# A change to a kernel

A Trainium2 kernel in Tile for eight cores. Each change is traced through the code before it is run; then its result is given, and at the end why.

## The inputs

From the reference program:

~~~python
kernel_name = 'mk_seq_preln_d1_jaxref_r4_5cbb7b'
_drawn_inputs = setup_float32
def setup_float32(seed: int=0):
    np.random.seed(seed)
    _w = jnp.asarray
    def _L0_attn_setup():
        import jax, jax.numpy as jnp
        import numpy as np
        B, S, E = (2, 1024, 256)
        H = 16
        W = 64
        def _chunk3(x):
            prev = jnp.pad(x[:, :-1], ((0, 0), (1, 0), (0, 0), (0, 0), (0, 0)))
            nxt = jnp.pad(x[:, 1:], ((0, 0), (0, 1), (0, 0), (0, 0), (0, 0)))
            return jnp.stack([prev, x, nxt], axis=-1)
        key = jax.random.key(0)
        ks = jax.random.split(key, 4)
        hs = jax.random.normal(ks[0], (B, S, E), jnp.float32)
        def lin(k):
            kw, kb = jax.random.split(k)
            return (jax.random.normal(kw, (E, E), jnp.float32) * 0.02, jax.random.normal(kb, (E,), jnp.float32) * 0.02)
        Wq, bq = lin(ks[1])
        Wk, bk = lin(ks[2])
        Wv, bv = lin(ks[3])
        return {'hidden_states': hs, 'Wq': Wq, 'bq': bq, 'Wk': Wk, 'bk': bk, 'Wv': Wv, 'bv': bv}
    _L0_attn_in = _L0_attn_setup()
    def _L0_ffn_setup():
        import jax, jax.numpy as jnp
        import numpy as np
        D = 256
        H = 1024
        E = 8
        TOPK = 2
        CAP_F = 1.25
        key = jax.random.key(0)
        ks = jax.random.split(key, 6)
        sc = 0.02
        return {'x': jax.random.normal(ks[0], (4, 512, D), jnp.float32), 'Wg': jax.random.normal(ks[1], (D, E), jnp.float32) * sc, 'bg': jnp.zeros((E,), jnp.float32), 'W1': jax.random.normal(ks[2], (E, D, H), jnp.float32) * sc, 'W2': jax.random.normal(ks[3], (E, D, H), jnp.float32) * sc, 'W3': jax.random.normal(ks[4], (E, H, D), jnp.float32) * sc}
    _L0_ffn_in = _L0_ffn_setup()
    _d = {'L0_attn_hidden_states': _L0_attn_in['hidden_states'], 'L0_attn_Wq': _L0_attn_in['Wq'], 'L0_attn_bq': _L0_attn_in['bq'], 'L0_attn_Wk': _L0_attn_in['Wk'], 'L0_attn_bk': _L0_attn_in['bk'], 'L0_attn_Wv': _L0_attn_in['Wv'], 'L0_attn_bv': _L0_attn_in['bv'], 'L0_ffn_Wg': _L0_ffn_in['Wg'], 'L0_ffn_bg': _L0_ffn_in['bg'], 'L0_ffn_W1': _L0_ffn_in['W1'], 'L0_ffn_W2': _L0_ffn_in['W2'], 'L0_ffn_W3': _L0_ffn_in['W3']}
    _x0 = _d['L0_attn_hidden_states']
    _d['L0_attn_hidden_states'] = jax.random.normal(jax.random.fold_in(jax.random.key(0), 1), (32, 512, 256), dtype=_x0.dtype)
    del _x0
    return _d
def setup_float32(seed=0):
    import zlib
    import numpy as np
    out = dict(_drawn_inputs(seed))
    spreads = {'L0_ffn_bg': (0.0, 0.749)}
    factors = {'L0_attn_Wq': 8.0,
     'L0_attn_bq': 8.0,
     'L0_attn_Wk': 8.0,
     'L0_attn_bk': 200.0,
     'L0_attn_bv': 2.787,
     'L0_ffn_Wg': 3.457,
     'L0_ffn_W1': 3.033,
     'L0_ffn_W2': 3.0,
     'L0_ffn_W3': 2.999}
    for name, (base, spread) in spreads.items():
        noise = np.random.default_rng([zlib.crc32(name.encode()), seed]).standard_normal(out[name].shape)
        drawn = base * np.exp(spread * noise) if base else spread * noise
        out[name] = jnp.asarray(drawn.astype(out[name].dtype))
    for name, factor in factors.items():
        out[name] = (out[name] * factor).astype(out[name].dtype)
    return out
def setup_inputs():
    return {k: jnp.asarray(v).astype(jnp.bfloat16) for k, v in setup_float32(0).items()}
~~~

## The kernel

This version passes the check below. Parts that the changes do not touch are left out, as marked.

~~~python
from contextlib import ExitStack
from itertools import chain
import concourse.bass as bass
import concourse.tile as tile
from concourse import mybir
from concourse.libnrt import PhysicalAddress, logical_to_physical_core_id
from concourse.masks import make_identity
from concourse.replica_groups import get_dma_mask_from_physical
from concourse.kernels.custom_comms.mesh import (
    tile_mesh_alltoall_device,
)
BF = mybir.dt.bfloat16
F16 = mybir.dt.float16
F32 = mybir.dt.float32
I32 = mybir.dt.int32
U32 = mybir.dt.uint32
ALU = mybir.AluOpType
ACTF = mybir.ActivationFunctionType
AX = mybir.AxisListType
NSTEP = 4
NE = 8
CAP = 2560
EPS = 1e-5
NT = 3
NPASS = 18 - NT
ROWS = (1024, 1536, 2048)
EARLY = 256
FLOORS = {1: 0, 2: 1}
VS = 4096
RW = 1216
FIELDS = {"x": (0, 256), "cnt": (1024, 9), "hot": (1060, 16), "wt": (1124, 2), "pos": (1132, 8), "tot": (1164, 9),
          "ms": (1200, 4)}
BIG = 65536.0
DEN_LO = 1e-20
DEN_HI = 1e30
REDO = 32
GROUPS = [list(range(8))]
def input_shard_spec():
    return {}
def bc(ap, shape):
    return ap.to_broadcast(shape)
def fld(buf, name):
    at, n = FIELDS[name]
    return buf[:, at:at + 4 * n].rearrange("p (t f) -> p t f", t=4)
class K:
    def __init__(self, tc, ins, outs):
        self.tc = tc
        self.nc = tc.nc
        self.ins = ins
        self.out = outs[0]
    def consts(self, pool, psum):
        nc, ins = self.nc, self.ins
        self.ident = pool.tile([128, 128], F16, name="ident")
        make_identity(nc, self.ident[:])
        self.identb = identb = pool.tile([128, 128], BF, name="identb")
        make_identity(nc, identb[:])
        wT = []
        for i, nm in enumerate(["Wq", "Wk", "Wv"]):
            w = pool.tile([128, 2, 256], BF, name="wld", bufs=3)
            nc.scalar.dma_start(w[:], ins["L0_attn_" + nm][:, :].rearrange("(t p) d -> p t d", p=128))
            ps = psum.tile([128, 2, 256], BF, name="tp", tag="tp")
# ... lines 62 to 66 left out
            o = pool.tile([128, 2, 256], BF, name="wT" + nm)
# ... lines 68 to 73 left out
        ones = pool.tile([128, 128], F16, name="ones")
        nc.vector.memset(ones[:], 1.0)
        self.ones = ones
        self.c128 = pool.tile([128, 128], F16, name="c128")
        nc.vector.memset(self.c128[:], 1.0 / 128)
        p0 = pool.tile([128, 1], F32, name="p0")
        self.p0 = p0
        self.pi = pi = pool.tile([128, 1], I32, name="pi")
        nc.gpsimd.iota(pi[:], [[0, 1]], base=0, channel_multiplier=1)
        pb = pool.tile([128, 1], I32, name="pb")
        nc.vector.tensor_single_scalar(pb[:], pi[:], 15, ALU.bitwise_and)
        nc.vector.tensor_single_scalar(p0[:], pb[:], 0.0, ALU.is_equal)
        po = pool.tile([128, 1], I32, name="po")
        nc.vector.tensor_single_scalar(po[:], pi[:], 16, ALU.bitwise_and)
        modd = pool.tile([128, 1], F32, name="modd")
        nc.vector.tensor_single_scalar(modd[:], po[:], 0.0, ALU.not_equal)
        meven = pool.tile([128, 1], F32, name="meven")
        nc.vector.tensor_single_scalar(meven[:], po[:], 0.0, ALU.is_equal)
        self.modd, self.meven = modd, meven
        self.iota8 = pool.tile([128, 8], U32, name="iota8")
        nc.gpsimd.iota(self.iota8[:], [[1, 8]], base=0, channel_multiplier=0)
        nc.vector.tensor_single_scalar(self.base_loc[:], self.iota8[:], float(VS), ALU.mult)
        self.mhalf = pool.tile([128, 4], F32, name="mhalf")
        nc.gpsimd.memset(self.mhalf[:], -0.5)
        bq16 = pool.tile([128, 2], BF, name="bq16")
# ... lines 99 to 101 left out
        self.bq = pool.tile([128, 2], F32, name="bq")
        nc.vector.tensor_single_scalar(self.bq[:], bq16[:], 0.25, ALU.mult)
        bk16 = pool.tile([128, 2], BF, name="bk16")
# ... lines 105 to 107 left out
        self.bv = pool.tile([128, 256], BF, name="bv")
        nc.scalar.dma_start(self.bv[:], ins["L0_attn_bv"][:].unsqueeze(0).to_broadcast([128, 256]))
        self.bg = pool.tile([128, 8], BF, name="bg")
        nc.scalar.dma_start(self.bg[:], ins["L0_ffn_bg"][:].unsqueeze(0).to_broadcast([128, 8]))
        self.Wg = pool.tile([128, 2, 8], BF, name="Wg")
        nc.scalar.dma_start(self.Wg[:], ins["L0_ffn_Wg"][:, :].rearrange("(k p) e -> p k e", p=128))
        bk32 = pool.tile([128, 2], F32, name="bk32")
        nc.vector.tensor_single_scalar(bk32[:], bk16[:], -1.0, ALU.mult)
        hm = pool.tile([128, 8], F32, name="hm")
        nc.gpsimd.memset(hm[:], 1.0)
        hm2 = pool.tile([128, 8], F32, name="hm2")
        nc.gpsimd.affine_select(hm2[:], hm[:], [[-16, 8]], ALU.is_ge, 0.0, base=0, channel_multiplier=1)
        hm3 = pool.tile([128, 8], F32, name="hm3")
        nc.gpsimd.affine_select(hm3[:], hm2[:], [[16, 8]], ALU.is_ge, 0.0, base=15, channel_multiplier=-1)
        self.BKn = pool.tile([128, 2, 8], F16, name="BKn")
        for g in range(2):
            nc.vector.tensor_scalar(self.BKn[:, g, :], hm3[:], bk32[:, g:g + 1], None, ALU.mult)
        def mask(name, pattern, base, cm, op):
            m = pool.tile([128, 128], F16, name=name)
            nc.gpsimd.affine_select(m[:], ones[:], pattern, op, 0.0, base=base, channel_multiplier=cm)
            return m
# ... lines 129 to 132 left out
        self.cnt = pool.tile([128, 2], I32, name="cnt")
        nc.gpsimd.iota(self.cnt[:, 0:1], [[0, 1]], base=0, channel_multiplier=1)
        nc.gpsimd.iota(self.cnt[:, 1:2], [[0, 1]], base=127, channel_multiplier=-1)
        self.i128 = pool.tile([128, 128], I32, name="i128")
        nc.gpsimd.iota(self.i128[:], [[1, 128]], base=0, channel_multiplier=0)
        ih = pool.tile([128, 8, 3], I32, name="ih")
        nc.gpsimd.iota(ih[:], [[VS // 128, 8], [1, 3]], base=0, channel_multiplier=0)
        self.hlist = pool.tile([128, 24], F16, name="hlist")
        self.hlist0 = pool.tile([128, 24], F16, name="hlist0")
        nc.gpsimd.tensor_copy(self.hlist0[:], ih[:].rearrange("p a b -> p (a b)"))
        nc.gpsimd.tensor_copy(self.hlist[:], ih[:].rearrange("p a b -> p (a b)"))
        self.ni = pool.tile([128, 16], I32, name="ni")
        nc.gpsimd.iota(self.ni[:], [[512, 4], [16, 4]], base=0, channel_multiplier=1)
        it = pool.tile([128, NPASS], I32, name="it")
        nc.gpsimd.iota(it[:], [[1, NPASS]], base=NT, channel_multiplier=0)
        self.itile = pool.tile([128, NPASS], F32, name="itile")
        nc.gpsimd.tensor_copy(self.itile[:], it[:])
    def late_consts(self):
        nc, pool, pi, p0 = self.nc, self.cst, self.pi, self.p0
        self.npad = cf = pool.tile([128, 2], F32, name="cf")
        nc.vector.tensor_copy(cf[:], self.cnt[:])
        self.haspad = ge1 = pool.tile([128, 2], F32, name="ge1")
        nc.vector.tensor_single_scalar(ge1[:], cf[:], 63.5, ALU.is_lt)
        z1 = pool.tile([128, 2], F32, name="z1")
# ... lines 157 to 162 left out
        self.m_all0 = pool.tile([128, 128], F16, name="m_all0")
        nc.vector.tensor_scalar(self.m_all0[:], self.ones[:], p0[:], None, ALU.mult)
        yield
        self.m_pre = pool.tile([128, 128], F16, name="m_pre")
        nc.vector.tensor_scalar(self.m_pre[:], self.m_lt[:], p0[:], None, ALU.mult)
        yield
        self.floor = pool.tile([128, 2, 8], F32, name="floor")
# ... lines 170 to 172 left out
        self.iota128 = pool.tile([128, 128], F16, name="iota128")
        nc.vector.tensor_copy(self.iota128[:], self.i128[:])
        yield
        p48 = pool.tile([128, 1], I32, name="p48")
        nc.vector.tensor_single_scalar(p48[:], pi[:], 4, ALU.arith_shift_right)
        p48f = pool.tile([128, 1], F32, name="p48f")
# ... lines 179 to 181 left out
        self.nidx = pool.tile([128, 16], F32, name="nidx")
        nc.vector.tensor_scalar(self.nidx[:], self.ni[:], p48f[:], None, ALU.add)
        yield
        self.trash = pool.tile([128, 1], F32, name="trash")
        nc.vector.tensor_single_scalar(self.trash[:], pi[:], -128.0, ALU.add)
    def load_weights(self, pool, es):
        nc, ins = self.nc, self.ins
        for e in es:
            w1 = pool.tile([128, 2, 1024], BF, name=f"W1_{e}", bufs=1)
            nc.sync.dma_start(w1[:], ins["L0_ffn_W1"][e].rearrange("(k p) h -> p k h", p=128))
            w2 = pool.tile([128, 2, 1024], BF, name=f"W2_{e}", bufs=1)
            nc.sync.dma_start(w2[:], ins["L0_ffn_W2"][e].rearrange("(k p) h -> p k h", p=128))
            w3 = pool.tile([128, 8, 256], BF, name=f"W3_{e}", bufs=1)
            nc.sync.dma_start(w3[:], ins["L0_ffn_W3"][e].rearrange("(k p) d -> p k d", p=128))
            self.W1.append(w1)
            self.W2.append(w2)
            self.W3.append(w3)
    def rstd(self, pool, mv, tag):
        nc = self.nc
        ve = pool.tile([128, 4], F32, name="ve", tag=tag + "ve")
        nc.vector.tensor_single_scalar(ve[:], mv[:, :, 1], EPS, ALU.add)
        r = pool.tile([128, 4], F32, name="rs", tag=tag + "rs")
        nc.gpsimd.tensor_tensor(r[:], ve[:], self.mhalf[:], ALU.pow)
        nb = pool.tile([128, 4], F32, name="nb", tag=tag + "nb")
        nc.gpsimd.tensor_tensor(nb[:], mv[:, :, 0], r[:], ALU.mult)
        nc.gpsimd.tensor_scalar(nb[:], nb[:], -1.0, None, ALU.mult)
        return ve, r, nb
    def load_x(self, j):
        nc = self.nc
        x = self.ins["L0_attn_hidden_states"]
        xt = self.apool.tile([128, 4, 256], BF, name=f"xt{j}", bufs=1)
        nc.sync.dma_start(
            xt[:], x[bass.ds(self.pid + 8 * j, 1), :, :].rearrange("b (t p) d -> p (b t) d", p=128)
        )
        self.xt.append(xt)
    def init_vb(self, g):
        memset, Vb = self.nc.gpsimd.memset, self.Vb[g]
        memset(Vb[0:64, :, :, 17:34], 0.0)
        memset(Vb[64:128, :, :, 0:17], 0.0)
        memset(Vb[0:64, :, :, 16:17], 1.0)
        memset(Vb[64:128, :, :, 33:34], 1.0)
    def init_p(self, g):
        self.nc.gpsimd.memset(self.P[g][:, :, :, 0:64], 0.0)
        self.nc.gpsimd.memset(self.P[g][:, :, :, 448:512], 0.0)
    def norm1(self, j):
        nc, pool = self.nc, self.apool
        xt = self.xt[j]
        st = pool.tile([128, 4, 6], F32, name="st")
        mv = pool.tile([128, 4, 2], F32, name="mv")
# ... lines 231 to 238 left out
        _, rs, nb = self.rstd(pool, mv, "a")
        xh = pool.tile([128, 4, 256], F16, name=f"xh{j % 3}", bufs=1)
# ... lines 241 to 252 left out
    def front(self, j, safe=False):
        nc, pool = self.nc, self.apool
        xt, xh = self.xt[j], self.xh[j]
        xT = pool.tile([128, 2, 576], F16, name="xT", bufs=1)
        QT = pool.tile([128, 2, 512], F16, name="QT")
        Kb = pool.tile([128, 2, 8, 2, 64], F16, name="Kb")
# ... lines 259 to 268 left out
        for g in range(2):
            for W in (self.WqT, self.WkT):
                ps = self.pp.tile([128, 512], F32, name="pj", tag="pj")
# ... lines 272 to 278 left out
                else:
                    Kr = pool.tile([128, 512], F16, name="Kr")
# ... lines 281 to 286 left out
        for w in range(4):
            sh = w // 2
            ps = self.pp.tile([128, 2, 256], F32, name="pj", tag="pj")
# ... lines 290 to 309 left out
        ps = self.pp.tile([128, 2, 16], F32, name="pj", tag="pj")
# ... lines 311 to 320 left out
    def scores(self, j, g, k):
        nc = self.nc
        xt, QT, Kb, Vb, pad = self.fr[j]
        P = self.P[g]
        lo = 128 if k == 0 else 64
        hi = 384 if k == 3 else 448
        tiles = [self.psS.tile([128, 2, 512], F32, name=f"S{h}", tag=f"S{h}") for h in range(2)]
# ... lines 328 to 344 left out
    def pv(self, j, g, m):
        nc, pool = self.nc, self.apool
        xt, QT, Kb, Vb, pad = self.fr[j]
        P = self.P[g]
        if g == 0 and m == 0:
            self.at.append(pool.tile([128, 4, 256], F32, name="at"))
            self.dn.append(pool.tile([128, 64], F32, name="dn"))
        po = self.po.tile([128, 136], F32, name="po", tag="po")
# ... lines 353 to 363 left out
    def finish_pv(self):
        if self.evac is None:
            return
        nc, pool = self.nc, self.apool
        j, g, m, po = self.evac
        self.evac = None
        at, dn, pad = self.at[j], self.dn[j], self.fr[j][4]
        pov = po[:].rearrange("p (h d) -> p h d", d=17)
        rec = dn[:, (m * 2 + g) * 8:(m * 2 + g + 1) * 8]
        if m in (0, 3):
            den = pool.tile([128, 8], F32, name="den")
            nc.vector.scalar_tensor_tensor(
                den[:], pad[:, m // 3, g * 8:(g + 1) * 8], self.npad[:, m // 3:m // 3 + 1], pov[:, :, 16],
                ALU.mult, ALU.add,
            )
            yield 1
            nc.vector.reciprocal(rec, den[:])
        else:
            nc.vector.reciprocal(rec, pov[:, :, 16])
        yield 1
        nc.vector.tensor_tensor(
            at[:, m, g * 128:(g + 1) * 128].rearrange("p (h d) -> p h d", d=16),
            pov[:, :, 0:16],
            rec.unsqueeze(2).to_broadcast([128, 8, 16]),
            ALU.mult,
        )
    def attention(self):
        nc, E = self.nc, mybir.EngineType
        with self.tc.manual_schedule(engines={E.PE, E.Activation, E.DVE, E.Pool}):
# ... lines 393 to 404 left out
            next(norms)
            def run(gens):
                more, busy = set(), list(gens)
                while busy:
                    turn, busy = busy, []
                    for p in turn:
                        r = next(p, 0)
                        if r == 1:
                            busy.append(p)
                        elif r is None:
                            more.add(p)
                return [p for p in gens if p in more]
            def step(others, posts):
                if i < 8 * NSTEP or self.idx[0] is not None:
                    return run(others + posts)
                first = run(others + posts[:1])
                return run(first) + posts[1:]
            live = [self.ffn_units()]
            while i < 8 * NSTEP + 4:
                if i == 0:
                    self.init_p(1)
                if i == 4:
                    self.init_vb(1)
                    fronts.append(self.late_consts())
                if i % 8 == 3 and i < 8 * NSTEP - 8:
                    fronts.append(self.front(i // 8 + 1))
                if i % 8 == 1 and 8 < i < 8 * NSTEP + 4:
                    posts.append(self.post(i // 8 - 1))
                both = step([self.finish_pv()] + fronts, posts)
                fronts, posts = [p for p in both if p in fronts], [p for p in both if p in posts]
                if i < 4:
                    fronts = run(run(fronts))
                if i < 8 * NSTEP:
                    j, r = divmod(i, 8)
                    self.scores(j, r // 4, r % 4)
                if 4 <= i < 8 * NSTEP + 4:
                    j, r = divmod(i - 4, 8)
                    self.pv(j, r // 4, r % 4)
                both = step(fronts, posts)
                fronts, posts = [p for p in both if p in fronts], [p for p in both if p in posts]
                if i < 2 or i % 2 == 0:
                    next(norms, None)
                if i == 8 * NSTEP:
                    junk = self.apool.tile([128, 1], F32, name="junk1", bufs=1)
                    nc.scalar.activation(junk[:], self.p0[:], ACTF.Silu)
                if i == 8 * NSTEP + 1:
                    self.load_last()
                if i >= 8 * NSTEP:
                    self.pump()
                i += 1
            run([self.finish_pv()])
            while posts or live:
                posts, live = step([], posts), run(live)
                self.pump()
                if not posts and self.over is None:
                    posts, self.over = [self.overflow(self.apool, self.po, "po")], 0
    def load_last(self):
        nc, ins, e = self.nc, self.ins, NE - 1
        w = self.ap1.tile([128, 3, 2048], BF, name="w7", tag="P0")
        views = []
        for i, (nm, k) in enumerate((("W1", 2), ("W2", 2), ("W3", 8))):
            v = w[:, i, :].rearrange("p (k h) -> p k h", k=k)
            nc.sync.dma_start(v, ins["L0_ffn_" + nm][e].rearrange("(k p) h -> p k h", p=128))
            views.append(v)
        for lst, v in zip((self.W1, self.W2, self.W3), views):
            lst.append(v)
    def pump(self):
        c = len(self.sent)
        self.tick += 1
        if c == NT * NE or self.idx[c // NE] is None or (c >= 12 and self.taken < 4 * (c // 4 - 2)):
            return
        if c % 4 == 0:
            t = f"xh{(1 + c // 4) % 3}"
            self.xr.append(self.apool.tile([128, 4, 256], F16, name="xr" + t, tag=t, bufs=1))
        ph, e = divmod(c, NE)
        self.nc.gpsimd.indirect_dma_start(
            self.xr[c // 4][:, c % 4, :], None, self.xin[ph][:, :],
            bass.IndirectOffsetOnAxis(ap=self.idx[ph][0][:, e:e + 1], axis=0),
        )
        self.sent.append(self.tick)
    def ffn_units(self):
# ... lines 486 to 488 left out
        ys = [pool.tile([128, 4, 256], BF, name="y4", tag="xT", bufs=1)]
        def place(c):
            if c == 2 * NE:
                ys.append(pool.tile([128, 4, 256], BF, name="y4b", tag="x2T", bufs=1))
            return ys[c // 4 % len(ys)][:, c % 4, :]
        def T(c):
            ps = self.pp.tile([128, 2, 128], F16, name="ftp0", tag="pj")
            for k in range(2):
                nc.tensor.transpose(ps[:, k, :], self.xr[c // 4][:, c % 4, k * 128:(k + 1) * 128], self.ident[:])
            self.taken = c + 1
            yield
            XT[c] = pool.tile([128, 2, 128], F16, name="XT0", tag="Kr")
            nc.scalar.copy(XT[c][:], ps[:])
        def A(c, u):
            if u == 0:
                hs[c] = pool.tile([128, 8, 128], BF, name="h0", tag="Kb")
            ps = self.psS.tile([128, 2, 4, 128], F32, name=f"ab{u}", tag=f"S{u}")
# ... lines 506 to 513 left out
            sl = pool.tile([128, 4, 128], F32, name="sl0", tag="QT")
# ... lines 515 to 517 left out
        def W(c):
            ph, e = divmod(c, NE)
            _, didx, inf = self.idx[ph]
            py = self.pp.tile([128, 256], F32, name="py0", tag="pj")
# ... lines 522 to 535 left out
        def here(c):
            return c < len(self.sent) and self.tick - self.sent[c] >= 2
# ... lines 538 to 559 left out
        live = []
# ... lines 561 to 569 left out
    def early(self, c):
        nc = self.nc
        if c == 2 * NE - 2:
            self.eb = self.ap1.tile([128, 2, 4096], BF, name="eb", tag="P1")
            self.cc = self.tc.collective(replica_groups=GROUPS, shared_outs=[self.eb[:, 0]], sems=4)
            self.ce = self.cc.__enter__()
        if c == 2 * NE - 1:
            nc.sync.dma_start(
                self.eb[0:16, 1], self.yy[128:128 + EARLY, :].rearrange("(p i) f -> p (i f)", i=16)
            )
        for n in {2 * NE: (0, 1), 2 * NE + 1: (2, 3)}.get(c, ()):
            part, sem = slice(n * 1024, n * 1024 + 1024), self.ce.sems[n]
            inc = self.ce.remote_dma_broadcast_einops(
                self.eb[:, 0, part], self.eb[0:16, 1, part], remote_sem=sem, repeat="R p f -> S (R p) f",
            )
            self.ce.wait_inc(sem, inc, acquire=[self.eb[:, 0, part]])
            if n == 3:
                self.cc.__exit__(None, None, None)
    def early_out(self, c):
        for r in {18: (0, 1), 19: (2, 3), 20: (4, 5), 21: (6, 7)}.get(c, ()):
            self.nc.scalar.dma_start(self.oview()[0:EARLY // 16, r], self.eb[16 * r:16 * r + 16, 0])
    def oview(self):
        return self.out.rearrange("b (t r p) d -> (b t) r (p d)", r=8, p=16)
    def transposes(self, src, pool, tag):
        nc = self.nc
        ps = pool.tile([128, 2, 512], F16, name="tp", tag=tag)
        for t in range(4):
            for k in range(2):
                nc.tensor.transpose(
                    ps[:, k, t * 128:(t + 1) * 128], src[:, t, k * 128:(k + 1) * 128], self.ident[:]
                )
        return ps
    def post(self, j):
        nc, pool = self.nc, self.apool
        last = j == NSTEP - 1
        psum, tag = ((self.po, "po"), (self.pp, "pj"))[j % 2]
        xt, x1, dn = self.xt[j], self.at[j], self.dn[j]
        st = pool.tile([128, 4, 6], F32, name="st2")
        mv = pool.tile([128, 4, 2], F32, name="mv2")
        for t in range(5):
# ... lines 610 to 613 left out
            if t < 4:
                yield
                add = (nc.vector if last else nc.gpsimd).tensor_tensor
                add(x1[:, t, :], x1[:, t, :], xt[:, t, :], ALU.add)
                yield
        ve, rs, nb = self.rstd(pool, mv, "b")
        yield
        snd = pool.tile([128, RW], F16, name="snd")
        sx, cnt, hot, wt, ms = (fld(snd, n) for n in ("x", "cnt", "hot", "wt", "ms"))
        for t in range(4):
            if last and t >= 2:
                nc.scalar.activation(
                    sx[:, t, :], x1[:, t, :], ACTF.Identity, bias=nb[:, t:t + 1], scale=rs[:, t:t + 1]
                )
            else:
                (nc.vector if last or (j == 1 and t > 1) else nc.gpsimd).tensor_scalar(
                    sx[:, t, :], x1[:, t, :], rs[:, t:t + 1], nb[:, t:t + 1], ALU.mult, ALU.add
                )
        yield
        gd = pool.tile([128, 2, 64], F32, name="gd")
        bad = pool.tile([128, 1], F32, name="bad")
# ... lines 635 to 639 left out
        if not last:
            yield
            yield
        nc.vector.tensor_scalar(
            cnt[:, :, 8:9], bad[:].unsqueeze(1).to_broadcast([128, 4, 1]), -1.0, 1.0, ALU.mult, ALU.add
        )
        nc.vector.tensor_mul(mv[:, :, 1], ve[:], rs[:])
        yield 1
        nc.vector.tensor_copy(ms[:, :, 0:2], mv[:])
        yield 1
        nc.vector.tensor_sub(ms[:, :, 2:4], mv[:], ms[:, :, 0:2])
        yield
        xT = pool.tile([128, 2, 512], F16, name="x2T", bufs=1)
        tp = self.transposes(sx, psum, tag)
        yield
        if j > 3:
            nc.scalar.copy(xT[:], tp[:])
        else:
            nc.vector.tensor_copy(xT[:], tp[:])
        yield
        pg = psum.tile([128, 4, 8], F32, name="pg", tag=tag)
# ... lines 661 to 665 left out
        yield
        lg = pool.tile([128, 4, 8], F32, name="lg")
        nc.vector.tensor_tensor(lg[:], pg[:], self.bg[:].unsqueeze(1).to_broadcast([128, 4, 8]), ALU.add)
        yield 1
        mx = pool.tile([128, 4, 8], F32, name="mx")
        mi = pool.tile([128, 4, 8], U32, name="mi")
# ... lines 672 to 678 left out
        dv = pool.tile([128, 4], F32, name="dv")
        nc.vector.tensor_sub(dv[:], mx[:, :, 1], mx[:, :, 0])
        o12 = hot.rearrange("p t (c e) -> p t c e", c=2)
        nc.vector.tensor_tensor(
            o12, self.iota8[:].unsqueeze(1).unsqueeze(1).to_broadcast([128, 4, 2, 8]),
            mi[:, :, 0:2].unsqueeze(3).to_broadcast([128, 4, 2, 8]), ALU.is_equal,
        )
        yield 1
        nc.vector.tensor_add(cnt[:, :, 0:8], hot[:, :, 0:8], hot[:, :, 8:16])
        yield
        th = pool.tile([128, 4], F32, name="th")
        nc.scalar.activation(th[:], dv[:], ACTF.Tanh, scale=0.5)
        pc = psum.tile([128, 5, 9], F32, name="pc", tag=tag)
        for t in range(4):
            for u in range(t + 1):
                nc.tensor.matmul(
                    pc[:, t, 0:8],
                    (self.tri_incl if u == t else self.ones)[:],
                    cnt[:, u, 0:8],
                    start=(u == 0),
                    stop=(u == t),
                )
        for u in range(4):
            nc.tensor.matmul(pc[:, 4, :], self.ones[:], cnt[:, u, :], start=(u == 0), stop=(u == 3))
        yield
        nc.vector.tensor_copy(fld(snd, "pos"), pc[:, 0:4, 0:8])
        nc.vector.tensor_copy(fld(snd, "tot"), pc[:, 4:5, :].to_broadcast([128, 4, 9]))
        nc.vector.tensor_scalar(wt[:, :, 0], th[:], -0.5, 0.5, ALU.mult, ALU.add)
        nc.vector.tensor_scalar(wt[:, :, 1], th[:], 0.5, 0.5, ALU.mult, ALU.add)
        rcv = self.apool.tile([128, RW], F16, name="rcv")
        rx, rcnt, rhot, rwt, rtot, rms = (fld(rcv, n) for n in ("x", "cnt", "hot", "wt", "tot", "ms"))
        tile_mesh_alltoall_device(
            self.tc, rcv[:], snd[:], "R (S p) f -> S (R p) f", replica_groups=GROUPS
        )
        for ph in range(max(0, j - 1), NT):
            for t in range(4):
                nc.sync.dma_start(self.nview(self.xin[ph], j, t), rx[:, t, :])
        for _ in range((15, 7, 7, 5)[j]):
            yield
        S = [128, 4, 8]
        pr = psum.tile([128, 7, 9], F32, name="pr", tag=tag)
        for t in range(4):
            for u in range(4):
                m = self.m_le if u < t else (self.m_eq if u == t else self.m_lt)
                nc.tensor.matmul(pr[:, t, 0:8], m[:], rcnt[:, u, 0:8], start=(u == 0), stop=(u == 3))
        nc.tensor.matmul(pr[:, 5, :], self.m_pre[:], rtot[:, 0, :], start=True, stop=True)
        for u in range(4):
            nc.tensor.matmul(pr[:, 4, 0:8], self.ones[:], rcnt[:, u, 0:8], start=(u == 0), stop=(u == 3))
        nc.tensor.matmul(pr[:, 6, :], self.m_all0[:], rtot[:, 0, :], start=True, stop=True)
        yield
        slot = pool.tile(S, F32, name="slot")
        gp = pool.tile([128, 8], F32, name="gp")
        seq = pool.tile(S, F32, name="seq")
# ... lines 732 to 735 left out
        yield 1
        nc.vector.tensor_tensor(seq[:], fld(rcv, "pos"), gp[:].unsqueeze(1).to_broadcast(S), ALU.add)
        nc.vector.tensor_tensor(self.base_loc[:], pr[:, 4, 0:8], self.base_loc[:], ALU.add)
        yield 1
        nc.vector.tensor_scalar(seq[:], seq[:], CAP + 0.5, BIG, ALU.is_gt, ALU.mult)
        nc.vector.tensor_tensor(self.base_glb[:], pr[:, 6, :], self.base_glb[:], ALU.add)
        vals = self.vals[:, j]
        for a in range(2):
            eng = nc.vector if last else nc.gpsimd
            eng.tensor_copy(vals[:, a, :, 0], self.nidx[:, j * 4:(j + 1) * 4])
            eng.tensor_copy(vals[:, a, :, 1], rwt[:, :, a])
        yield
        nc.vector.tensor_add(slot[:], slot[:], seq[:])
        yield 1
        prod = pool.tile([128, 2, 4, 8], F32, name="prod")
        nc.vector.tensor_tensor(
            prod[:], rhot.rearrange("p t (c e) -> p c t e", c=2),
            slot[:].unsqueeze(1).to_broadcast([128, 2, 4, 8]), ALU.mult,
        )
        yield 1
        ia = pool.tile([128, 8], F32, name="ia")
        nc.vector.tensor_reduce(ia[:], prod[:].rearrange("p c t e -> p (c t) e"), AX.X, ALU.add)
        yield
        ii = pool.tile([128, 8], I32, name="ii")
        nc.vector.tensor_copy(ii[:], ia[:])
        yield 1
        hl = pool.tile([128, 2, 8], I32, name="hl")
        nc.vector.tensor_single_scalar(hl[:, 0], ii[:], 7, ALU.arith_shift_right)
        nc.vector.tensor_single_scalar(hl[:, 1], ii[:], 127, ALU.bitwise_and)
        yield 1
        hf = self.hf[:, j]
        nc.vector.tensor_copy(hf, hl[:])
        if j in FLOORS:
            nc.vector.tensor_tensor(self.base_loc[:], self.base_loc[:], self.floor[:, FLOORS[j]], ALU.max)
        yield
        parts = []
        yield from self.digits(pool, hf, vals, parts)
        yield
        pi = psum.tile([128, 2, 24], F32, name="pi", tag=tag)
        self.invert(pi, parts)
        yield
        if j == 0:
            nc.vector.tensor_copy(self.info[:], pi[:])
        else:
            nc.vector.tensor_tensor(self.info[:], pi[:], self.info[:], ALU.add)
            yield 1
            yield from self.finish_route(j - 1)
            for _ in range(0 if self.safe else 3):
                self.pump()
        yield
        rm = pool.tile([128, 4, 2], F32, name="rm")
        nc.vector.tensor_add(rm[:], rms[:, :, 0:2], rms[:, :, 2:4])
        res = pool.tile([128, 4, 256], BF, name="res", bufs=1)
        for t in range(4):
            if j == 1:
                nc.scalar.activation(
                    res[:, t, :], rx[:, t, :], ACTF.Identity, bias=rm[:, t, 0:1], scale=rm[:, t, 1:2]
                )
            else:
                (nc.vector if j > 1 else nc.gpsimd).tensor_scalar(
                    res[:, t, :], rx[:, t, :], rm[:, t, 1:2], rm[:, t, 0:1], ALU.mult, ALU.add
                )
                if j > 1:
# ... lines 799 to 801 left out
    def digits(self, pool, hf, vals, parts, fast=True):
        nc = self.nc
        eq = pool.tile([128, 8, 24], F16, name="eq")
        nc.vector.tensor_tensor(
            eq[:], self.hlist[:].unsqueeze(1).to_broadcast([128, 8, 24]),
            hf[:, 0].unsqueeze(2).to_broadcast([128, 8, 24]), ALU.is_equal,
        )
        yield 1
        oh = pool.tile([128, 8, 2, 24], F16, name="oh", bufs=1)
        nc.vector.tensor_tensor(
            oh[:], eq[:].unsqueeze(2).to_broadcast([128, 8, 2, 24]),
            vals.rearrange("p a t c -> p (a t) c").unsqueeze(3).to_broadcast([128, 8, 2, 24]), ALU.mult,
        )
        yield
        ols = []
        for i in range(8):
            ol = pool.tile([128, 128], F16, name="ol", bufs=8)
            (nc.vector if fast or i < 5 else nc.gpsimd).tensor_scalar(
                ol[:], self.iota128[:], hf[:, 1, i:i + 1], None, ALU.is_equal
            )
            ols.append(ol)
            if i == 3:
                yield
        parts.extend((ols, oh))
    def invert(self, pi, parts):
        ols, oh = parts
        for i in range(8):
            self.nc.tensor.matmul(pi[:], ols[i][:], oh[:, i], start=(i == 0), stop=(i == 7))
    def nview(self, d, j, t):
        return d[j * 512:(j + 1) * 512, :].rearrange("(r t p) f -> t r p f", r=8, t=4)[t]
    def finish_route(self, ph):
# ... lines 833 to 835 left out
        f = self.cst.tile([128, 2, NE], F32, name=f"inf{ph}")
# ... lines 837 to 839 left out
        gidx = self.cst.tile([128, n], I32, name=f"gidx{ph}")
        didx = self.cst.tile([128, n], I32, name=f"didx{ph}")
        d = self.cst.tile([128, n], F32, name=f"d{ph}")
        z = self.cst.tile([128, n], F32, name=f"z{ph}")
        nc.vector.tensor_copy(gidx[:], f2[:, 0])
        nc.vector.tensor_single_scalar(z[:], f2[:, 1], 0.0, ALU.is_equal)
        nc.vector.tensor_scalar(d[:], f2[:, 0], -1.0, self.trash[:], ALU.mult, ALU.add)
        self.idx[ph] = (gidx, didx, f2)
        yield 1
        nc.vector.tensor_mul(d[:], d[:], z[:])
        yield 1
        nc.vector.scalar_tensor_tensor(didx[:], d[:], 128.0, f2[:, 0], ALU.add, ALU.add)
    def ffn(self, ph, e):
        nc, pool = self.nc, self.fpool
        gidx, didx, inf = self.idx[ph]
        xr = pool.tile([128, 256], F16, name="xr", bufs=3)
        nc.gpsimd.indirect_dma_start(
            xr[:], None, self.xin[ph][:, :], bass.IndirectOffsetOnAxis(ap=gidx[:, e:e + 1], axis=0)
        )
        ps = self.ptf.tile([128, 2, 128], F16, name="ftp", tag="ftp")
        for k in range(2):
            nc.tensor.transpose(ps[:, k, :], xr[:, k * 128:(k + 1) * 128], self.ident[:])
        XT = pool.tile([128, 2, 128], F16, name="XT")
        nc.vector.tensor_copy(XT[:], ps[:])
        h = pool.tile([128, 8, 128], BF, name="h")
        for u in range(2):
            pa = self.pab.tile([128, 4, 128], F32, name="pa", tag="pa")
            pb = self.pab.tile([128, 4, 128], F32, name="pb", tag="pb")
# ... lines 868 to 874 left out
            sl = pool.tile([128, 4, 128], F32, name="sl", tag="sl")
            nc.scalar.activation(sl[:], pa[:], ACTF.Silu)
            nc.vector.tensor_tensor(h[:, u * 4:(u + 1) * 4, :], sl[:], pb[:], ALU.mult)
        py = self.pyp.tile([128, 256], F32, name="py", tag="py")
        for hh in range(8):
            nc.tensor.matmul(py[:], h[:, hh, :], self.W3[e][:, hh, :], start=(hh == 0), stop=(hh == 7))
        y = pool.tile([128, 256], BF, name="y", bufs=4)
# ... lines 882 to 886 left out
    def run(self):
        nc, tc = self.nc, self.tc
        self.pid = nc.sync.partition_id()
        self.safe, self.over = False, None
        self.xr, self.sent, self.tick, self.taken = [], [], 0, 0
        with ExitStack() as outer:
            def sb(name, bufs=1, st=outer):
                return st.enter_context(tc.sbuf_pool(name=name, bufs=bufs))
            def pm(name, bufs=1, st=outer):
                return st.enter_context(tc.psum_pool(name=name, bufs=bufs))
            self.cst = cst = sb("cst")
            dram = outer.enter_context(tc.tile_pool(name="dram", bufs=1, space=bass.MemoryType.DRAM))
            self.xin = [dram.tile([ROWS[p], 256], F16, name=f"xin{p}") for p in range(NT)]
            self.yy = dram.tile([ROWS[-1] + 128, 256], BF, name="yy")
            self.hf = cst.tile([128, NSTEP, 2, 8], F32, name="hf")
            self.vals = cst.tile([128, NSTEP, 2, 4, 2], F16, name="vals")
            self.info = cst.tile([128, 2, 24], F32, name="info")
            self.idx = [None] * NT
            self.base_loc = cst.tile([128, 8], F32, name="base_loc")
            self.base_glb = cst.tile([128, 9], F32, name="base_glb")
            nc.vector.memset(self.base_glb[:], 0.0)
            with tc.psum_pool(name="pt0", bufs=3) as pt0:
                self.consts(cst, pt0)
            self.zt = cst.tile([128, 256], BF, name="zt")
            nc.gpsimd.memset(self.zt[:], 0.0)
            with ExitStack() as mid:
                self.wts = sb("wts", 1, mid)
                self.W1, self.W2, self.W3 = [], [], []
                self.apool = sb("att", 2, mid)
                self.po = pm("po", 2, mid)
                with ExitStack() as inn:
                    self.ap1 = ap1 = sb("att1", 1, inn)
                    self.psS, self.pp = pm("psS", 1, inn), pm("pp", 2, inn)
                    self.P = [ap1.tile([128, 4, 4, 512], BF, name=f"P{g}") for g in range(2)]
                    self.Vb = [ap1.tile([128, 8, 8, 34], F16, name=f"Vb{g}") for g in range(2)]
                    self.pad = [ap1.tile([128, 2, 16], F32, name=f"pad{g}") for g in range(2)]
                    self.xt, self.xh, self.fr, self.at, self.dn = [], [], [], [], []
                    for j in range(NSTEP):
                        self.load_x(j)
                    self.attention()
            code = self.over
            n = nc.values_load(code[0:1, 0:1], min_val=0, max_val=NPASS + REDO)
            with tc.If(n == 0, preferred_fallthrough_block=True) as cmp:
                self.tail(1)
            with cmp.Else():
                with ExitStack() as again:
                    self.wts = sb("wts2", 1, again)
                    self.apool = sb("att3", 2, again)
                    self.po = pm("po2", 2, again)
                    self.W1, self.W2, self.W3 = [], [], []
                    self.load_weights(self.wts, range(NE - 1))
                    with tc.If(n < REDO):
                        self.extra(n, sb, pm)
                    with tc.If(n >= REDO):
                        self.redo(sb, pm)
                self.tail(0)
    def tail(self, q0):
        nc, tc = self.nc, self.tc
        with tc.sbuf_pool(name="fin", bufs=1) as fp:
            fa = fp.tile([128, 7, 4096], BF, name="fa")
            yv = self.yy[128:, :].rearrange("(p i) f -> p (i f)", i=16)
            NQ = 8
            with tc.collective(replica_groups=GROUPS, shared_outs=[fa[:]], sems=NQ) as cc:
                for arm in tc.SwitchCoreId([mybir.EngineType.Pool], n=256):
# ... lines 951 to 966 left out
                    else:
                        cc.wait_entry_barrier(synchronizes=[fa[:]])
                        for q in range(q0, NQ):
                            cc.wait_inc(
                                cc.sems[q], sum(m.bit_count() for m in masks[1:]), acquire=[fa[16 * q:16 * q + 16]]
                            )
# ... lines 973 to 978 left out
    def ffn_pools(self, sb, pm, st):
        self.fpool = sb("ffn", 2, st)
        self.pab, self.ptf, self.pyp = pm("pab", 2, st), pm("ptf", 1, st), pm("pyp", 1, st)
        for w in (self.W1, self.W2, self.W3):
            del w[NE - 1:]
        self.load_weights(self.fpool, [NE - 1])
    def redo(self, sb, pm):
# ... lines 986 to 989 left out
        self.safe = True
# ... lines 991 to 993 left out
        with ExitStack() as inn:
            ap1 = sb("att2", 1, inn)
            self.spool = sb("safe", 2, inn)
            self.pp, self.psr = pm("pp", 2, inn), pm("psr", 2, inn)
            self.Vb = [ap1.tile([128, 8, 8, 34], F16, name=f"Vb{g}") for g in range(2)]
            self.pad = [ap1.tile([128, 2, 16], F32, name=f"pad{g}") for g in range(2)]
            self.Ps = [ap1.tile([128, 4, 128], BF, name=f"Ps{g}") for g in range(2)]
            self.nopad = ap1.tile([128, 2], F32, name="nopad")
# ... lines 1002 to 1022 left out
    def extra(self, n, sb, pm):
        with ExitStack() as inn:
            self.ffn_pools(sb, pm, inn)
            with self.tc.For_i(0, n):
                self.extra_pass()
    def safe_attention(self, j):
        nc, pool = self.nc, self.spool
        xt, QT, Kb, Vb, pad = self.fr[j]
        mx = pool.tile([128, 4, 16], F32, name="smx")
        for m in range(4):
            c0, c1 = max(0, 2 * m - 1), min(8, 2 * m + 3)
            for g in range(2):
                for r in range(4):
                    rows, h = slice(r * 32, (r + 1) * 32), g * 8 + 2 * r
                    ps = self.psr.tile([128, c1 - c0, 2, 64], F32, name="sr", tag="sr")
# ... lines 1038 to 1048 left out
        for i in range(2):
            pm = pool.tile([128, 16], F32, name="spm")
            nc.vector.tensor_scalar(pm[:], pad[:, i], self.nopad[:, i:i + 1], None, ALU.add)
            nc.vector.tensor_max(mx[:, 3 * i], mx[:, 3 * i], pm[:])
        nm = pool.tile([128, 2, 4, 16], BF, name="snm")
        nc.vector.tensor_single_scalar(nm[:, 0], mx[:], -1.0, ALU.mult)
        res = pool.tile([128, 4, 16], F32, name="sres")
# ... lines 1056 to 1062 left out
        self.at.append(self.apool.tile([128, 4, 256], F32, name="at"))
        self.dn.append(self.apool.tile([128, 64], F32, name="dn"))
        for m in range(4):
            for g in range(2):
                po = self.po.tile([128, 136], F32, name="po", tag="po")
                for r in range(4):
                    rows, h = slice(r * 32, (r + 1) * 32), g * 8 + 2 * r
                    L = pool.tile([128, 2, 2, 64], BF, name="sL")
                    nc.vector.tensor_copy(L[:], nm[:, :, m, h:h + 2].unsqueeze(3).to_broadcast([128, 2, 2, 64]))
                    P = self.Ps[r % 2]
                    ps = self.psr.tile([128, 4, 128], F32, name="sk", tag="sk")
# ... lines 1074 to 1095 left out
    def overflow(self, pool, psum, tag):
        nc = self.nc
        ti = pool.tile([128, 2, NSTEP, 8], I32, name="ti", bufs=1)
        nc.vector.tensor_copy(ti[:, 0], self.hf[:, :, 0, :])
        nc.vector.tensor_single_scalar(ti[:, 1], ti[:, 0], 31, ALU.bitwise_and)
        tf = pool.tile([128, 2, NSTEP * 8], F32, name="tf", bufs=1)
# ... lines 1102 to 1106 left out
        top = pool.tile([128, 1], F32, name="top", bufs=1)
        nc.vector.tensor_add(tf[:, 0], tf[:, 0], tf[:, 1])
        nc.vector.tensor_reduce(top[:], tf[:, 0], AX.X, ALU.max)
        hit = pool.tile([128, NPASS], F16, name="hit", bufs=1)
        nc.vector.tensor_scalar(hit[:], self.itile[:], top[:], None, ALU.is_le)
        yield
        ps = psum.tile([128, NPASS], F32, name="po_hit", tag=tag)
        nc.tensor.matmul(ps[:], self.ones[:], hit[:], start=True, stop=True)
        yield
        need = pool.tile([128, NPASS + 1], F32, name="need", bufs=1)
        nc.vector.tensor_single_scalar(need[:, 0:NPASS], ps[:], 0.5, ALU.is_ge)
        nc.vector.tensor_reduce(need[:, NPASS:], need[:, 0:NPASS], AX.X, ALU.add)
        bad = pool.tile([128, 1], F32, name="badg", bufs=1)
        nc.vector.tensor_scalar(bad[:], self.base_glb[:, 8:9], 0.5, float(REDO), ALU.is_ge, ALU.mult)
        self.over = self.cst.tile([128, 1], I32, name="over")
        nc.vector.tensor_add(self.over[:], need[:, NPASS:], bad[:])
    def extra_pass(self):
        nc, pool = self.nc, self.fpool
        nc.vector.tensor_single_scalar(self.hlist[:], self.hlist[:], 1.0, ALU.add)
        pi = self.pyp.tile([128, 2, 24], F32, name="pi2", tag="py")
# ... lines 1127 to 1135 left out
        for _ in self.finish_route(NT - 1):
# ... lines 1137 to 1139 left out
def kernel(tc, ins, outs):
    K(tc, ins, outs).run()
~~~

## The check

Each version is built for the chip and then run in the instruction-level simulator with its race detector on. The run must end, and the outputs must be finite and agree with the reference within bounds. A version can fail by a data race, a semaphore race, a deadlock, NaN or inf, wrong values, a read of memory that it has not written, or a refusal by the build. The simulator fills memory that was never written with NaN and refuses most reads of bytes that still belong to an earlier tile. Tile gives a tile its slot at its first write; tiles of one tag take their slots in the order in which the code first writes them, while other ready work may be reordered; a deadlock over slots is found when the kernel is built.

## Change 1, to the kernel above

~~~diff
--- before.py
+++ after.py
@@ -6,9 +6,6 @@
 from concourse.libnrt import PhysicalAddress, logical_to_physical_core_id
 from concourse.masks import make_identity
 from concourse.replica_groups import get_dma_mask_from_physical
-from concourse.kernels.custom_comms.mesh import (
-    tile_mesh_alltoall_device,
-)
 BF = mybir.dt.bfloat16
 F16 = mybir.dt.float16
 F32 = mybir.dt.float32
@@ -450,6 +447,8 @@
                 if i == 8 * NSTEP + 1:
                     self.load_last()
                 if i >= 8 * NSTEP:
+                    live = run(live)
+                if self.idx[0] is not None:
                     self.pump()
                 i += 1
             run([self.finish_pv()])
@@ -601,7 +600,7 @@
         return ps
     def post(self, j):
         nc, pool = self.nc, self.apool
-        last = j == NSTEP - 1
+        last, quick = j == NSTEP - 1, j == 1 and not self.safe
         psum, tag = ((self.po, "po"), (self.pp, "pj"))[j % 2]
         xt, x1, dn = self.xt[j], self.at[j], self.dn[j]
         st = pool.tile([128, 4, 6], F32, name="st2")
@@ -629,7 +628,8 @@
                 (nc.vector if last or (j == 1 and t > 1) else nc.gpsimd).tensor_scalar(
                     sx[:, t, :], x1[:, t, :], rs[:, t:t + 1], nb[:, t:t + 1], ALU.mult, ALU.add
                 )
-        yield
+        if not quick:
+            yield
         gd = pool.tile([128, 2, 64], F32, name="gd")
         bad = pool.tile([128, 1], F32, name="bad")
         nc.vector.tensor_single_scalar(gd[:, 0, :], dn[:], 1.0 / DEN_HI, ALU.is_ge)
@@ -637,7 +637,7 @@
         nc.vector.scalar_tensor_tensor(gd[:, 1, :], dn[:], 1.0 / DEN_LO, gd[:, 0, :], ALU.is_le, ALU.mult)
         yield 1
         nc.vector.tensor_reduce(bad[:], gd[:, 1, :], AX.X, ALU.min)
-        if not last:
+        if not last and not quick:
             yield
             yield
         nc.vector.tensor_scalar(
@@ -663,6 +663,10 @@
                 nc.tensor.matmul(
                     pg[:, t, :], xT[:, k, t * 128:(t + 1) * 128], self.Wg[:, k, :], start=(k == 0), stop=(k == 1)
                 )
+        rcv = self.apool.tile([128, RW], F16, name="rcv")
+        rx, rcnt, rhot, rwt, rtot, rms = (fld(rcv, n) for n in ("x", "cnt", "hot", "wt", "tot", "ms"))
+        cm = self.tc.collective(replica_groups=GROUPS, shared_outs=[rcv[:]], sems=1)
+        cc = cm.__enter__()
         yield
         lg = pool.tile([128, 4, 8], F32, name="lg")
         nc.vector.tensor_tensor(lg[:], pg[:], self.bg[:].unsqueeze(1).to_broadcast([128, 4, 8]), ALU.add)
@@ -705,15 +709,15 @@
         nc.vector.tensor_copy(fld(snd, "tot"), pc[:, 4:5, :].to_broadcast([128, 4, 9]))
         nc.vector.tensor_scalar(wt[:, :, 0], th[:], -0.5, 0.5, ALU.mult, ALU.add)
         nc.vector.tensor_scalar(wt[:, :, 1], th[:], 0.5, 0.5, ALU.mult, ALU.add)
-        rcv = self.apool.tile([128, RW], F16, name="rcv")
-        rx, rcnt, rhot, rwt, rtot, rms = (fld(rcv, n) for n in ("x", "cnt", "hot", "wt", "tot", "ms"))
-        tile_mesh_alltoall_device(
-            self.tc, rcv[:], snd[:], "R (S p) f -> S (R p) f", replica_groups=GROUPS
-        )
+        inc = cc.remote_dma_broadcast_einops(
+            rcv[:], snd[:], remote_sem=cc.sems[0], rearrange="R (S p) f -> S (R p) f"
+        )
+        cc.wait_inc(cc.sems[0], inc, acquire=[rcv[:]])
+        cm.__exit__(None, None, None)
         for ph in range(max(0, j - 1), NT):
             for t in range(4):
                 nc.sync.dma_start(self.nview(self.xin[ph], j, t), rx[:, t, :])
-        for _ in range((15, 7, 7, 5)[j]):
+        for _ in range((15, 5, 7, 5)[j]):
             yield
         S = [128, 4, 8]
         pr = psum.tile([128, 7, 9], F32, name="pr", tag=tag)
@@ -744,7 +748,7 @@
             eng = nc.vector if last else nc.gpsimd
             eng.tensor_copy(vals[:, a, :, 0], self.nidx[:, j * 4:(j + 1) * 4])
             eng.tensor_copy(vals[:, a, :, 1], rwt[:, :, a])
-        yield
+        yield 1 if quick else None
         nc.vector.tensor_add(slot[:], slot[:], seq[:])
         yield 1
         prod = pool.tile([128, 2, 4, 8], F32, name="prod")
@@ -755,7 +759,7 @@
         yield 1
         ia = pool.tile([128, 8], F32, name="ia")
         nc.vector.tensor_reduce(ia[:], prod[:].rearrange("p c t e -> p (c t) e"), AX.X, ALU.add)
-        yield
+        yield 1 if quick else None
         ii = pool.tile([128, 8], I32, name="ii")
         nc.vector.tensor_copy(ii[:], ia[:])
         yield 1
@@ -767,9 +771,9 @@
         nc.vector.tensor_copy(hf, hl[:])
         if j in FLOORS:
             nc.vector.tensor_tensor(self.base_loc[:], self.base_loc[:], self.floor[:, FLOORS[j]], ALU.max)
-        yield
+        yield 1 if quick else None
         parts = []
-        yield from self.digits(pool, hf, vals, parts)
+        yield from self.digits(pool, hf, vals, parts, quick)
         yield
         pi = psum.tile([128, 2, 24], F32, name="pi", tag=tag)
         self.invert(pi, parts)
@@ -799,7 +803,7 @@
                     yield
         for t in range(4):
             nc.sync.dma_start(self.nview(self.yy[128:, :], j, t), res[:, t, :])
-    def digits(self, pool, hf, vals, parts, fast=True):
+    def digits(self, pool, hf, vals, parts, quick=False):
         nc = self.nc
         eq = pool.tile([128, 8, 24], F16, name="eq")
         nc.vector.tensor_tensor(
@@ -816,11 +820,11 @@
         ols = []
         for i in range(8):
             ol = pool.tile([128, 128], F16, name="ol", bufs=8)
-            (nc.vector if fast or i < 5 else nc.gpsimd).tensor_scalar(
+            nc.vector.tensor_scalar(
                 ol[:], self.iota128[:], hf[:, 1, i:i + 1], None, ALU.is_equal
             )
             ols.append(ol)
-            if i == 3:
+            if i == 3 and not quick:
                 yield
         parts.extend((ols, oh))
     def invert(self, pi, parts):
~~~

### Trace

1. The diff, hunk by hunk.
- Import of `tile_mesh_alltoall_device` removed.
- `attention`: `live = run(live)` for `i >= 32`, and `pump()` on any trip with `idx[0]` set.
- `post`: `quick` is true for j = 1 outside the redo. It drops one yield after `sx` and two after `bad`.
- `rcv` (tag rcv, 2 slots) and the collective (1 semaphore) open after the `pg` matmuls. The send becomes `remote_dma_broadcast_einops` plus `wait_inc`.
- The wait count for j = 1 goes from 7 to 5.
- Three yields (after `vals`, `ia` and `hf`) become `yield 1` when quick.
- `digits`: parameter `fast` becomes `quick`, all `ol` go to VectorE, and the `i == 3` yield is skipped when quick.

2. Import. The only printed call of `tile_mesh_alltoall_device` was in `post`, and it is replaced. `redo` is partly left out, so a call there cannot be excluded, but nothing printed suggests one.

3. Early pump. Does the gather reuse a slot too soon? `t = f"xh{(1 + c // 4) % 3}"` gives xh1 for c = 0..3, xh2 for 4..7 and xh0 for 8..11. The last x tile under xh0 belongs to j = 3. Its front starts at i = 19 and reads that tile in its transposes in the same trip. `idx[0]` is set only in `finish_route(0)` inside `post(1)`, near i = 29, so c = 8 is later still. The gathered `xin[0]` is written for j = 0 and 1 before that point; for j = 2 `range(max(0, j - 1), NT)` starts at 1. The gather closes.

4. Early `live`. `scores` last runs at i = 31, so tags S0 and S1 have no new score tile at i = 32. `load_last` at i = 33 appends expert 7 long before c = 7 is reached. Most of `ffn_units` is left out, so its exact turn count is not traced.

5. Collective. It opens after `pg`, and yields pass until the send. `cc.sems[0]` has one `wait_inc` with the `inc` returned by the send, and `acquire=[rcv[:]]` stands before the `rx` reads. All of `snd` that is sent in the printed fields (`pos`, `tot`, `wt`) is written above the send. `early` uses the same pattern of an opened context across turns. Do two overlap? `post(0)` holds its context at about steps 15 to 18, and `post(1)` at about steps 28 to 31 on the scale of step 6. They are disjoint.

6. Turn counting. Did the shorter `post(1)` stay behind `post(0)`? `run` advances a generator to its next plain `yield`; one that gives 1 continues in the same run. Each trip with 4 <= i < 32 makes two such runs. `posts.append(self.post(i // 8 - 1))` fires at i = 9 and i = 17, so `post(1)` starts 16 runs later.
Plain yields removed from j = 1: 1 + 2 + 2 (waits 7 to 5) + 3 + 1 = 9. Before the diff `post(1)` already had 15 − 7 = 8 fewer, so it trailed by 16 − 8 = 8 runs at `info`. Now it has 17 fewer against a start gap of 16. By the printed yields it reaches `info` one run before `post(0)`. Yields on left-out lines of `post` shift both alike unless they depend on j.

7. Real numbers, run 0 being the first run at i = 9, counting printed yields.
`post(0)`: 8 in the norm loop, 9 after rstd, 10 after `sx`, 12 after `bad`, 13 after `ms`, 14, 15, 16 through `tp`, the copy and `pg`, 17 after `cnt`, 18 after `pc`, 33 after the waits, 34 after `pr`, 35, 36, 37 through `vals`, `ia`, `hf`. So `eq` and `oh` are issued in run 37, `ol` 0..3 in run 38, `ol` 4..7 in run 39, `invert` in run 40 and the `info` copy in run 41.
`post(1)`: 8, 9, 10 after `ms`, 11, 12, 13, 14, 15 after `pc`, 20 after the waits, 21 after `pr`. Then `yield 1` carries it through `vals`, `ia`, `hf`, `eq` and `oh` in run 16 + 21 = 37. All `ol` come in run 38, `invert` in run 39 and the `info` add in run 40.

8. `base_loc` and `base_glb`: `post(0)` adds in run 34, `post(1)` in run 37. That order holds, so routing bases are not the problem.

9. `oh`: `oh = pool.tile([128, 8, 2, 24], F16, name="oh", bufs=1)` has a single slot. In run 37 `post(0)` is earlier in the list and needs one `yield 1` before its `oh`; `post(1)` needs many more. The write order is therefore oh of `post(0)`, then oh of `post(1)`.
The second write needs the slot released by `self.nc.tensor.matmul(pi[:], ols[i][:], oh[:, i], ...)` of `post(0)`. That matmul is in run 40 and also needs the `ol` tiles that VectorE makes for `post(0)` in runs 38 and 39. `manual_schedule(engines={E.PE, E.Activation, E.DVE, E.Pool})` keeps VectorE in code order, so those `ol` writes stand behind the blocked `oh` write.
VectorE waits for TensorE's `invert(0)`, and `invert(0)` waits for later VectorE work: a cycle. TensorE closes a second one, since `invert(1)` in run 39 precedes `invert(0)` in run 40 and needs the blocked `oh`. The Trainium skill's PSUM page gives VectorE as strict FIFO, so the hardware queue offers no way round.

10. `ol` has `bufs=8`. In run 38 `post(0)` writes four and `post(1)` eight, twelve tiles before either invert, so this tag blocks as well.

11. `info`: `post(1)` adds to `self.info` in run 40 while `post(0)` copies its first value in run 41. This reads a tile before its first write, a fault of kind G, but the slot cycle of steps 9 and 10 stands in front of it in VectorE's order.

12. `digits` rename: `extra_pass` is left out where it may call it. A positional `False` stays legal; a keyword `fast` would not. No guess is made.

13. Weighing. The slot cycle on `oh` follows from the printed counts and does not depend on timing, and slot deadlocks are found at build. The unwritten `info` read ranks second, as it would come first only if tracing checks it. A j-dependent yield on a left-out line of `post` could undo both. Forecast: the build should report a deadlock over slots in the digits stage of posts 0 and 1.

Verdict before the run: it deadlocks (chance of passing: 13 in 100).

### Result

The version read memory that it had not written, or went out of bounds.

~~~text
concourse.bass_interp.WorkerFailure: Worker process crashed during simulation: 1 (exit code 1), 2 (exit code 1), 3 (exit code 1), 4 (exit code 1), 5 (exit code 1), 6 (exit code 1), 7 (exit code 1), 8 (exit code 1)
Worker 1 raised RuntimeError: Attempt to read data for sbuf tensor info_107 (id: 8) accessed memory that's uninitialized
(The other workers' errors are in this exception's `raised`, and on stderr.)
~~~

## Trying a fix

Step 11 found it: `info_107` is `self.info`, which `post(1)` adds to in run 40, before the copy of `post(0)` in run 41. The repair must order the posts by progress, before `pr`, so that `base_loc`, `oh`, `ol` and `info` all keep their order.

~~~diff
--- before.py
+++ after.py
@@ -720,4 +720,6 @@
         for _ in range((15, 5, 7, 5)[j]):
             yield
+        while self.routed < j:
+            yield
         S = [128, 4, 8]
         pr = psum.tile([128, 7, 9], F32, name="pr", tag=tag)
@@ -779,4 +781,5 @@
         self.invert(pi, parts)
         yield
+        self.routed = j + 1
         if j == 0:
             nc.vector.tensor_copy(self.info[:], pi[:])
@@ -894,4 +897,5 @@
         self.safe, self.over = False, None
         self.xr, self.sent, self.tick, self.taken = [], [], 0, 0
+        self.routed = 0
         with ExitStack() as outer:
             def sb(name, bufs=1, st=outer):
~~~

`post(1)` now holds before `pr` until `post(0)` has issued its `info` copy in run 41, so its own `oh`, `ol` and add come later, the add near run 45. By the printed counts the later posts never wait there. The guard holds no PSUM tile. The remaining risk is the earlier `live` and `pump`: the use of the `pj` slots beside the posts rests partly on lines left out. That risk is moderate. Chance of passing: 66 in 100.

The patched version passed the check.

The pass confirms that the hold cures the order of the `info` writes; the patched version was not run on a chip. The try's "must order the posts by progress, before `pr`" asks too much: by the printed counts step 8 already had `base_loc` in order, and a hold before `digits` would do. By the printed counts `pr` of `post(1)` moves from run 36 to 41 and its add from 40 to 45, so five of the nine runs that the change took out are given back.

## Why change 1 failed

The code's rule: `self.info` must get its first write, the `tensor_copy` at j = 0, before j = 1's add into it, and only yield counts ordered the two generators. No semaphore makes the add wait for a copy issued after it. Before the change the nine extra plain yields put the add in run 49 by the printed counts.

A chip would be harmed (not run): the add takes leftover SBUF content, and the later copy overwrites `post(1)`'s contribution.

The trace in hindsight. Step 11 had the reported fault, but steps 11 and 13 put the slot cycle of steps 9 and 10 in front. Step 9's cycle rested on "`manual_schedule(engines={E.PE, E.Activation, E.DVE, E.Pool})` keeps VectorE in code order", taken from a name alone, and steps 9 and 10 both rested on the printed interleaving of the two `digits`. The skill page's strict FIFO describes the queue once it is filled, not the order in which the builder fills it.

All workers reached simulation, so the build found no such cycle. With the interleaving of step 7 a cycle would stand even if VectorE's other work were reordered, because tiles of one tag keep the code's order of first writes. The last four `ol` of `post(0)` come after the eight of `post(1)`, so they wait for `invert(1)`; that waits for the `oh` of `post(1)`, which waits for the end of `invert(0)`, which needs those four `ol`. So the exact interleaving is what likely differed, through a left-out yield that depends on j, and step 13's "follows from the printed counts" claimed more than the counts could carry. If `post(1)` is one run further ahead, its `oh` and `ol` come before those of `post(0)` and the cycle is gone, while the add still precedes the copy. The `info` fault survives that shift, so it deserved the higher rank.

In the patched version the printed counts no longer form that cycle: `post(0)` writes `oh` in run 37 and inverts in run 40, ahead of `post(1)`'s `oh` in run 42.

To carry over. When yields are removed from one of several interleaved generators that share an accumulator, count the runs to the initialising write in one and to the first read in the other. Where lines are left out, shift the counts by a run either way, and rank a fault that survives the shift above one that needs the exact interleaving or an assumed scheduling rule.
